# A change to a kernel

A Trainium2 kernel in raw Bass. Each change is traced through the code before it is run; then its result is given, and at the end why.

## The inputs

From the reference program:

~~~python
kernel_name = 'mk_prb_d1_jaxref_r4_a3a1dd'
~~~

The reference program's inputs, by name, type and shape:

~~~text
L0_attn_x: float32 [2, 2048, 256]
L0_attn_Wqk_t: float32 [256, 256]
L0_attn_Wv_t: float32 [256, 256]
L0_attn_Wo_t: float32 [256, 256]
L0_attn_tau_t: float32 [16, 1, 1]
L0_attn_Wqk_c: float32 [256, 256]
L0_attn_Wv_c: float32 [256, 256]
L0_attn_Wo_c: float32 [256, 256]
L0_attn_tau_c: float32 [8, 1, 1]
L0_attn_ln1_w: float32 [256]
L0_attn_ln1_b: float32 [256]
L0_attn_ln2_w: float32 [256]
L0_attn_ln2_b: float32 [256]
L0_attn_gamma1: float32 [256]
L0_attn_gamma2: float32 [256]
L0_ffn_router_W: float32 [256, 8]
L0_ffn_router_b: float32 [8]
L0_ffn_W1: float32 [8, 256, 1024]
L0_ffn_b1: float32 [8, 1024]
L0_ffn_W2: float32 [8, 1024, 256]
L0_ffn_b2: float32 [8, 256]
~~~

## The kernel

This version passes the check below. Parts that the changes do not touch are left out, as marked.

~~~python
from contextlib import ExitStack
import numpy as np
import concourse.bass as bass
from concourse import mybir
F32 = mybir.dt.float32
BF16 = mybir.dt.bfloat16
I32 = mybir.dt.int32
U32 = mybir.dt.uint32
ALU = mybir.AluOpType
# ... lines 10 to 17 stand in the diff
        return
    eng.wait_ge(sem, value)
def apart(eng):
    eng.nop(nofuse=True)
def build(nc, x, Wqk_t, Wv_t, Wo_t, tau_t, Wqk_c, Wv_c, Wo_c, tau_c, ln1_w, ln1_b, ln2_w, ln2_b,
          gamma1, gamma2, router_W, router_b, W1, b1, W2, b2, out):
    NB, S, D = x.shape
    H = tau_t.shape[0]
    CH = tau_c.shape[0]
    DH = D // H
    CD = D // CH
    NE, _, F = W1.shape
    KC = D // P
    FC = F // P
    TOK = NB * S
    TILES = TOK // P
    TB = S // P
    GT = 4
    GROUPS = TILES // GT
    GN = GT * P
    GB = GROUPS // NB
    HC = P // DH
    SLOT_TILES = (TOK - NE) // P + NE
# ... lines 41 to 44 left out
    xt = x.rearrange("b (t p) d -> p (b t) d", p=P)
    outt = out.rearrange("b (t p) d -> p (b t) d", p=P)
# ... lines 47 to 50 left out
    xn_rows = nc.dram_tensor("xn_rows", [P, TILES, D], F32).ap()
    b1_cols = nc.dram_tensor("b1_cols", [NE, P, FC], F32).ap()
    with ExitStack() as ctx:
        def sb(name, shape, dt=F32):
            return ctx.enter_context(nc.sbuf_tensor(name, shape, dt))
        def sem(name):
            return ctx.enter_context(nc.semaphore(name))
        ps = ctx.enter_context(nc.psum_tensor("ps", [P, 8, 512], F32))
        XNW = sb("XNW", [P, 3 * 2 * KC * F])
        XN = XNW[:, 0:TILES * D].rearrange("p (t d) -> p t d", t=TILES)
# ... lines 61 to 65 left out
        YG = Vflat[:, 0:TILES * D].rearrange("p (t d) -> p t d", t=TILES)
        ident = sb("ident", [P, P])
# ... lines 68 to 72 left out
        woc = sb("woc", [P, KC, D])
        wvcT = sb("wvcT", [P, KC, D])
# ... lines 75 to 79 left out
        g2r = sb("g2r", [P, D])
        tau_e = sb("tau_e", [P, NB * H])
        tauc = sb("tauc", [P, KC])
        ones = sb("ones", [P, P])
        blockones = sb("blockones", [P, P])
        diag = sb("diag", [P, CD])
        gate = sb("gate", [P, TILES])
# ... lines 87 to 89 left out
        mv1 = sb("mv1", [P, 2, GT, 2])
        mv2 = sb("mv2", [P, 2, GT, 2])
        st1 = sb("st1", [P, 2, GT, 6])
        ve1 = sb("ve1", [P, 2, GT])
        ve2 = sb("ve2", [P, 2, GT])
        rs1 = sb("rs1", [P, 2, GT])
        rs2 = sb("rs2", [P, 2, GT])
        xg = sb("xg", [P, 2, GT, D])
        work = sb("work", [P, 16640])
        def views(area):
            at = [0]
            def take(shape, dt=F32):
                n = int(np.prod(shape))
                words = n if dt == F32 else n // 2
                v = area[:, at[0]:at[0] + words]
                at[0] += words
                assert at[0] <= area.shape[1], at[0]
                if dt != F32:
                    v = v.bitcast(dt)
                if len(shape) > 1:
                    names = "abcdef"[:len(shape)]
                    v = v.rearrange("p (" + " ".join(names) + ") -> p " + " ".join(names),
                                    **{k: s for k, s in zip(names, shape)})
                return v
            return take
        take = views(Aflat[:, :])
# ... lines 116 to 120 left out
        take = views(work[:, :])
# ... lines 122 to 225 left out
        def fill_v(i, hh):
            nc.gpsimd.tensor_copy(scale[:, hh:hh + 1], tau_e[:, bass.ds(2 * i + hh, 1)]).then_inc(scale_set, 1)
# ... lines 228 to 231 left out
        with nc.Block() as block:
            @block.sync
            def _(sp):
                def load_x(G, par):
                    at_least(sp, xn_ready, G - 1)
                    sp.dma_start(xg[:, par], xt[:, bass.ds(G * GT, GT), :]).then_inc(xload[par], 16)
                def keep(G, par):
                    sp.wait_ge(xn_ready, G + 1)
                    sp.dma_start(XN[:, bass.ds(G * GT, GT), :], xng[:, par]).then_inc(xn_kept[par], 16)
                    sp.dma_start(xn_rows[:, bass.ds(G * GT, GT), :], xng[:, par]).then_inc(xn_kept[par], 16)
# ... lines 242 to 290 left out
            def _(pool):
# ... lines 292 to 323 left out
                def rstd1(G, par):
                    pool.wait_ge(var1_ready, G + 1)
                    nc.gpsimd.tensor_tensor(rs1[:, par], ve1[:, par], nhalf[:, :], ALU.pow).then_inc(rstd1_ready, 1)
# ... lines 327 to 329 left out
                def back(G, par):
                    def step(n):
                        pool.wait_ge(pool_step, 3 + 2 * G + n)
                    rows = slice(0, 64)
                    w = wp[rows, par]
                    pool.wait_ge(w_taken, G + 1)
                    nc.gpsimd.tensor_tensor(wr[rows], wf[rows], w[:, 0], ALU.subtract).then_inc(pool_step, 1)
                    step(1)
                    apart(pool)
                    nc.gpsimd.tensor_copy(w[:, 1], wr[rows]).then_inc(pool_step, 1)
                    step(2)
                    nc.gpsimd.tensor_tensor(w[:, 2], wr[rows], w[:, 1], ALU.subtract).then_inc(w_split, 1)
# ... lines 342 to 354 left out
                pool.wait_ge(v_taken, 2 * GB)
# ... lines 356 to 360 left out
            def _(dve):
                def stats_x(G, par):
                    def step(n):
                        dve.wait_ge(stats1_step, G * 2 + n)
                        apart(dve)
# ... lines 366 to 375 left out
                    nc.vector.tensor_scalar(ve1[:, par], mv1[:, par, :, 1], EPS, None, ALU.add).then_inc(var1_ready, 1)
                def make_xn(G, par):
                    def step(n):
                        dve.wait_ge(stats2_step, G * 2 + n)
                        apart(dve)
# ... lines 381 to 397 left out
                    nc.vector.tensor_scalar(ve2[:, par], mv2[:, par, :, 1], EPS, None, ALU.add).then_inc(var2_ready, 1)
# ... lines 399 to 404 left out
                def back(G, par):
                    dve.wait_ge(q_taken, 2 * G + 2)
                    at_least(dve, q_split, G)
                    nc.vector.tensor_tensor(qr, qf, qp[:, par, 0], ALU.subtract).then_inc(rest_ready, 1)
# ... lines 409 to 411 left out
                    nc.vector.tensor_tensor(qp[:, par, 2], qr, qp[:, par, 1], ALU.subtract).then_inc(q_split, 1)
# ... lines 413 to 427 left out
                nc.vector.tensor_scalar(tau_e[:, :], tau_e[:, :], 2.0 * QK_SCALE, None, ALU.mult).then_inc(scales_made, 1)
# ... lines 429 to 434 left out
                dve.wait_ge(router_done, GROUPS)
                nc.vector.tensor_tensor(lg, ps[:, 2, 0:TILES * NE].rearrange("p (t e) -> p t e", e=NE),
                                        rb.unsqueeze(1).broadcast_to([P, TILES, NE]), ALU.add).then_inc(lg_ready, 1)
                back(GROUPS - 1, 1)
                rows, w = slice(0, 64), wp[0:64, 1]
                dve.wait_ge(w_taken, GROUPS)
                dve.wait_ge(w_split, GROUPS - 1)
                nc.vector.tensor_tensor(wr[rows], wf[rows], w[:, 0], ALU.subtract).then_inc(last_w_step, 1)
                dve.wait_ge(last_w_step, 1)
                nc.vector.tensor_copy(w[:, 1], wr[rows]).then_inc(last_w_step, 1)
                dve.wait_ge(last_w_step, 2)
                nc.vector.tensor_tensor(w[:, 2], wr[rows], w[:, 1], ALU.subtract).then_inc(w_split, 1)
            @block.scalar
            def _(act):
                def group(G, par):
                    for k in range(4):
# ... lines 451 to 455 left out
                        if k < 2:
                            nc.scalar.copy(xnT[:, par, k], ps[:, k]).then_inc(tr_taken, 1)
# ... lines 458 to 461 left out
                    for M in range(KC):
                        act.wait_ge(q_ready, 2 * G + M + 1)
# ... lines 464 to 468 left out
                        nc.scalar.copy(qf[:, M], ps[:, 3 + M]).then_inc(q_taken, 1)
# ... lines 470 to 478 left out
                    nc.scalar.copy(wf[0:64], ps[0:64, 7]).then_inc(w_taken, 1)
# ... lines 480 to 486 left out
                nc.scalar.copy(b1T, ps[:, 0, 0:NE * FC]).then_inc(b1_copied, 1)
                nc.scalar.copy(wvcT[:, :, :], ps[:, 1].rearrange("p (a b) -> p a b", a=KC))
            @block.tensor
            def _(pe):
                def turn(G, par):
                    for k in range(4):
                        src = xng if k < 2 else zg
                        if k == 0:
                            pe.wait_ge(xn_ready, G + 1)
                        if k == 2:
                            pe.wait_ge(z_ready, G + 1)
                        at_least(pe, tr_taken, 4 * G + k - 1)
                        for t in range(GT):
                            last = nc.tensor.transpose(ps[:, k % 2, t * P:(t + 1) * P],
                                                       src[:, par, t, (k % 2) * P:(k % 2 + 1) * P], ident[:, :])
                        last.then_inc(tr_ready, 1)
# ... lines 503 to 541 left out
                pe.wait_ge(tr_taken, 4 * GROUPS)
# ... lines 543 to 558 left out
        PAIRS = NB * H // 2
        STEPS = 2 * TB
        FIRST = PAIRS - SLOT_TILES // 3
        assert SLOT_TILES == 3 * (PAIRS - FIRST)
        SUBS = 10
        TILE_DMAS = 5
        AV, Y, RING = 4, 5, 6
# ... lines 566 to 575 left out
        y_taken = sem("y_taken")
# ... lines 577 to 585 left out
        def plan(i, experts):
            steps = []
            for s in range(STEPS):
# ... lines 589 to 597 left out
                if s == TB + 1:
# ... lines 599 to 603 left out
            for uses in uses_by_step:
                for u in uses:
                    table[u] = k
                    k += 1
            return table
# ... lines 609 to 614 stand in the diff
                def load_stack(i, hh):
                    at_least(sp, logits_ready, 2 * (STEPS * (i - 1) + TB * (hh + 1)))
                    fill_stack(sp, i, hh)
                def load_tile(i, tt):
                    n = 3 * (i - FIRST) + tt
                    at_least(sp, y_taken, n - 2)
                    e = sp.value_load(emap[0:1, bass.ds(n, 1)], min_val=0, max_val=NE - 1)
                    def get(dst, src):
                        sp.dma_start(dst, src).then_inc(tile_loaded[tt], 16)
                    get(xs[:, tt], x_slots[bass.ds(n * P, P), :])
                    get(w1s[:, tt], W1[bass.ds(e, 1)].rearrange("e (c p) f -> p (e c) f", p=P))
                    get(b1s[:, tt], b1_cols[bass.ds(e, 1)].rearrange("e p c -> (e p) c"))
                    get(w2s[:, tt], W2[bass.ds(e, 1)].rearrange("e (c p) n -> p (e c) n", p=P))
                    get(b2s[:, tt], b2[bass.ds(e, 1), :].broadcast_to([P, D]))
                sp.wait_ge(zero_made, 1)
                sp.dma_start(x_slots.rearrange("(k p) d -> p k d", p=P),
                             zero.unsqueeze(1).broadcast_to([P, SLOT_TILES, D])).then_inc(slots_zeroed, 16)
# ... lines 632 to 640 left out
                for par in range(2):
                    sp.wait_ge(parts_stored[par], PART_DMAS * 16 * GROUPS // 2)
# ... lines 643 to 647 left out
                sp.wait_ge(scattered, 16 * TILES)
                for tt in range(3):
                    load_tile(FIRST, tt)
                load_stack(FIRST, 0)
                load_stack(FIRST, 1)
                def ahead(i):
                    load_tile(i + 1, 0)
                    load_stack(i + 1, 0)
                    load_tile(i + 1, 1)
                    load_tile(i + 1, 2)
# ... lines 658 to 663 stand in the diff
                    at_least(pool, av_done, STEPS * (i - 1) + TB * (hh + 1))
                    apart(pool)
                    fill_v(i, hh)
                def store_y(i, tt):
                    n = 3 * (i - FIRST) + tt
                    pool.wait_ge(y_taken, n + 1)
                    pool.dma_start(y_slots[bass.ds(n * P, P), :], ysb[:, tt]).then_inc(y_stored[tt], 16)
                pool.wait_ge(routed, 1)
                pool.wait_ge(slots_zeroed, 16)
                for par in range(2):
                    pool.wait_ge(xn_kept[par], 32 * GROUPS // 2)
                for t in range(TILES):
                    if t == TILES // 2:
                        copy_v(1, 0)
                    nc.gpsimd.indirect_dma_start(x_slots, bass.IndirectOffsetOnAxis(ap=pos_u[:, t:t + 1], axis=0),
                                                 XN[:, t], None).then_inc(scattered, 16)
# ... lines 680 to 691 left out
                for tt in range(3):
                    pool.wait_ge(y_stored[tt], 16 * (PAIRS - FIRST))
            @block.scalar
            def _(act):
                def body(i, route=False):
                    for s in range(STEPS):
                        g = STEPS * i + s
                        if route and s == 2:
                            act.wait_ge(logits_shifted, 1)
                            nc.scalar.activation(ex, lg, ACT.Exp).then_inc(logits_exp, 1)
                        if s % TB == 0:
                            act.wait_ge(scale_set, 2 * i + s // TB + 1)
# ... lines 704 to 715 left out
            def _(dve):
                nc.vector.memset(ps[:, AV], 0.0).then_inc(o_cleared, 1)
                def take_o(i, hh):
                    head = 2 * i + hh
                    dve.wait_ge(av_done, TB * (head + 1))
                    nc.vector.tensor_copy(osb[:, hh], ps[:, AV]).then_inc(o_copied, 1)
                def norm(i, experts, use, hh, shift):
# ... lines 723 to 727 left out
                    nc.vector.reciprocal(r, t4[:, :, :, DH]).then_inc(rec_ready, 1)
# ... lines 729 to 733 left out
                def body(i, experts):
                    uses = plan(i, experts)
                    use = use_numbers(uses)
                    for s in range(STEPS):
# ... lines 738 to 741 left out
                        for u in uses[s]:
# ... lines 743 to 748 left out
                            if kind == "x":
                                nc.vector.tensor_copy(xsT[:, a, b], ps[:, bank(i, k), 0:P]).then_inc(ring_taken, 1)
                            else:
                                nc.vector.tensor_scalar(hT[:, b], ps[:, bank(i, k), 0:P], b1s[:, a, b:b + 1], 0.0,
                                                        ALU.add, ALU.max).then_inc(ring_taken, 1)
                        if experts and s < 3 * SUBS and s % SUBS == SUBS - 1:
                            tt = s // SUBS
                            dve.wait_ge(y_ready, 3 * (i - FIRST) + tt + 1)
                            at_least(dve, y_stored[tt], 16 * (i - FIRST))
                            nc.vector.tensor_tensor(ysb[:, tt], ps[:, Y, 0:D], b2s[:, tt], ALU.add).then_inc(y_taken, 1)
                n = [0]
                def mark(ins):
                    n[0] += 1
                    ins.then_inc(dve_route_step, 1)
                    dve.wait_ge(dve_route_step, n[0])
# ... lines 764 to 770 left out
                nc.vector.tensor_tensor(lg, lg, over_experts(mx), ALU.subtract).then_inc(logits_shifted, 1)
# ... lines 772 to 822 left out
            def _(pe):
# ... lines 824 to 853 left out
                def body(i, experts, last_one=False, route=False):
                    uses = plan(i, experts)
                    use = use_numbers(uses)
                    for s in range(STEPS):
# ... lines 858 to 867 left out
                        sub, tt = s % SUBS, s // SUBS
                        for u in uses[s]:
# ... lines 870 to 874 left out
                            elif kind == "x":
                                if b == 0:
                                    pe.wait_ge(tile_loaded[a], 16 * TILE_DMAS * (i - FIRST + 1))
                                nc.tensor.transpose(ps[:, bank(i, k), 0:P], xs[:, a, b * P:(b + 1) * P],
                                                    ident[:, :]).then_inc(ring_ready, 1)
# ... lines 880 to 886 left out
                        if experts and tt < 3 and sub >= 2:
                            c = sub - 2
                            pe.wait_ge(ring_taken, ring_base(i, experts) + use[("h", tt, c)] + 1)
                            if c == 0:
                                at_least(pe, y_taken, 3 * (i - FIRST) + tt)
                            ins = nc.tensor.matmul(ps[:, Y, 0:D], hT[:, c], w2s[:, tt, c],
                                                   start=(c == 0), stop=(c == FC - 1))
                            if c == FC - 1:
                                ins.then_inc(y_ready, 1)
# ... lines 896 to 899 left out
                with pe.Fori(1, FIRST) as i:
                    body(i, False)
                body(FIRST, True)
                with pe.Fori(FIRST + 1, PAIRS - 1) as i:
                    body(i, True)
                body(PAIRS - 1, True, True)
                at_least(pe, ring_taken, ring_base(PAIRS, True) - 1)
                turn_o(PAIRS, 0, 1, -1)
        take = views(work[:, :])
        At = take([2, GT, D])
        AT = take([2, KC, GN])
# ... lines 911 to 932 stand in the diff
        wo_ready = sem("wo_ready")
        x1_ready = sem("x1_ready")
        c_step = sem("c_step")
# ... lines 936 to 988 stand in the diff
                    b, t0 = G // GB, (G % GB) * GT
                    if not isinstance(G, int) or G >= 2:
                        act.wait_ge(ring3_ready, 4 * G - 8)
                    for t in range(GT):
                        last = nc.scalar.copy(
                            At[:, par, t].rearrange("p (h d) -> p h d", h=H),
                            A[:, bass.ds(b * H, H), bass.ds(t0 + t, 1)].rearrange("p h t d -> p (h t) d"))
                    last.then_inc(at_copied, 1)
                def take_at(G, par):
                    for c in range(KC):
                        act.wait_ge(ring3_ready, use_a(G) + c + 1)
                        if c == 0:
                            at_least(act, wo_ready, 2 * (G - 1))
                        nc.scalar.copy(AT[:, par, c], ps[:, c]).then_inc(ring3_taken, 1)
                def take_a2(G, par):
# ... lines 1004 to 1035 stand in the diff
            @block.vector
# ... lines 1037 to 1043 stand in the diff
                    for k in range(2):
                        dve.wait_ge(wo_ready, 2 * G + k + 1)
                        xv = XN[:, bass.ds(G * GT + 2 * k, 2)]
                        nc.vector.tensor_tensor(xv, ps[:, 2 + k].rearrange("p (t d) -> p t d", t=2), xv,
                                                ALU.add).then_inc(x1_ready, 1)
# ... lines 1049 to 1055 stand in the diff
                        last = nc.vector.bn_aggr(mv1[:, par, t], st1[:, par, t])
# ... lines 1057 to 1145 stand in the diff
            @block.tensor
            def _(pe):
                def attn_out(G, par):
                    pe.wait_ge(at_copied, G + 1)
                    for c in range(KC):
                        at_least(pe, ring3_taken, use_a(G) + c - 1)
                        for t in range(GT):
                            last = nc.tensor.transpose(ps[:, c, t * P:(t + 1) * P], At[:, par, t, c * P:(c + 1) * P],
                                                       ident[:, :])
                        last.then_inc(ring3_ready, 1)
                    pe.wait_ge(ring3_taken, use_a(G) + 2)
                    for k in range(2):
                        at_least(pe, x1_ready, 2 * (G - 1) + k + 1)
                        for t in range(2):
                            for c in range(KC):
                                last = nc.tensor.matmul(ps[:, 2 + k, t * D:(t + 1) * D],
                                                        AT[:, par, c, (2 * k + t) * P:(2 * k + t + 1) * P], wo[:, c],
                                                        start=(c == 0), stop=(c == KC - 1))
                        last.then_inc(wo_ready, 1)
                def gram_of(G, par):
                    b = G // GB
                    pe.wait_ge(a2_ready, G + 1)
                    for c in range(KC):
                        pe.wait_ge(ring3_taken, use_a2(G) + c - 1)
                        for t in range(GT):
# ... lines 1171 to 1227 stand in the diff
                    for k in range(2):
                        at_least(pe, fin_taken, 2 * (G - 2) + k + 1)
                        for t in range(2):
                            for c in range(KC):
                                last = nc.tensor.matmul(ps[:, FIN[par] + k, t * D:(t + 1) * D],
                                                        a2s[:, par, c, (2 * k + t) * P:(2 * k + t + 1) * P],
# ... lines 1234 to 1242 stand in the diff
        "tau_t": "L0_attn_tau_t", "Wqk_c": "L0_attn_Wqk_c", "Wv_c": "L0_attn_Wv_c", "Wo_c": "L0_attn_Wo_c",
        "tau_c": "L0_attn_tau_c", "ln1_w": "L0_attn_ln1_w", "ln1_b": "L0_attn_ln1_b", "ln2_w": "L0_attn_ln2_w",
        "ln2_b": "L0_attn_ln2_b", "gamma1": "L0_attn_gamma1", "gamma2": "L0_attn_gamma2",
        "router_W": "L0_ffn_router_W", "router_b": "L0_ffn_router_b", "W1": "L0_ffn_W1", "b1": "L0_ffn_b1",
        "W2": "L0_ffn_W2", "b2": "L0_ffn_b2"}
# ... lines 1248 to 1262 left out
~~~

## The check

Each version is built for the chip and then run in the instruction-level simulator with its race detector on. The run must end, and the outputs must be finite and agree with the reference within bounds. A version can fail by a data race, a semaphore race, a deadlock, NaN or inf, wrong values, a read of memory that it has not written, or a refusal by the build. The simulator fills memory that was never written with NaN and refuses most reads of bytes that still belong to an earlier tile.

## Change 1, to the kernel above

~~~diff
--- before.py
+++ after.py
@@ -10,8 +10,6 @@
 ACT = mybir.ActivationFunctionType
 AX = mybir.AxisListType
 P = 128
-ALG_P = 10
-FIN = (2, 6)
 EPS = 1e-5
 def at_least(eng, sem, value):
     if isinstance(value, int) and value <= 0:
@@ -609,6 +607,8 @@
         def bank(i, k):
             first = 0 if isinstance(i, int) and i == 0 else 1
             return RING + (first + k) % 2
+        x_again = [sem("x_again0"), sem("x_again1")]
+        xn_back = sem("xn_back")
         with nc.Block() as block:
             @block.sync
             def _(sp):
@@ -658,6 +658,13 @@
                     load_stack(i + 1, 1)
                 with sp.Fori(FIRST, PAIRS - 1) as i:
                     ahead(i)
+                for G in (0, 1):
+                    sp.dma_start(xg[:, G], xt[:, G * GT:(G + 1) * GT, :]).then_inc(x_again[G], 16)
+                for tt, groups in ((0, (0, 1, 6, 7)), (1, (2, 3)), (2, (4, 5))):
+                    sp.wait_ge(y_taken, 3 * (PAIRS - 1 - FIRST) + tt + 1)
+                    for G in groups:
+                        at = slice(G * GT, (G + 1) * GT)
+                        sp.dma_start(XN[:, at], xn_rows[:, at]).then_inc(xn_back, 16)
             @block.gpsimd
             def _(pool):
                 def copy_v(i, hh):
@@ -911,22 +918,23 @@
         a2g = take([2, GT, D])
         a2T = take([KC, TOK])
         a2s = At.rearrange("p g t (c n) -> p g (t c n)", c=KC).rearrange("p g (c n) -> p g c n", c=KC)
-        og = a2g
         take_m = views(XN_REST)
         gram = take_m([NB, KC, D])
         t1 = take_m([NB, KC, D])
         rr = take_m([NB, KC, D])
         mb = take_m([NB, KC, D])
-        pblk = take([NB * KC, P])
-        dd = take([NB * KC, CD])
-        dm = take([NB * KC, CD])
-        ll = take([NB * KC, CD])
-        c4 = take([3, NB * KC])
+        pblk = take([NB, KC, P])
+        dd = take([NB, KC, CD])
+        dm = take([NB, KC, CD])
+        ll = take([NB, KC, CD])
+        c4 = take([NB, 3, KC])
+        T_BANK, D_BANK, R_BANK, M_BANK = (6, 5), (7, 7), (4, 4), (6, 5)
+        FIN = (2, 0)
         def use_a(G):
             return 0 if isinstance(G, int) and G == 0 else 4 * G - 2
         def use_a2(G):
             return 4 * G + 2 if isinstance(G, int) and G == GROUPS - 1 else 4 * G + 4
-        gathered = sem("gathered")
+        gathered = [sem("gathered0"), sem("gathered1")]
         at_copied = sem("at_copied")
         ring3_ready = sem("ring3_ready")
         ring3_taken = sem("ring3_taken")
@@ -936,53 +944,63 @@
         var3_ready = sem("var3_ready")
         rstd3_ready = sem("rstd3_ready")
         a2_ready = sem("a2_ready")
+        expert_added = sem("expert_added")
+        x_added = sem("x_added")
         gram_cleared = sem("gram_cleared")
         gram_done = sem("gram_done")
         gram_copied = sem("gram_copied")
-        alg_pe = sem("alg_pe")
-        alg_dve = sem("alg_dve")
+        corner_turned = sem("corner_turned")
+        t_ready = sem("t_ready")
+        t_copied = sem("t_copied")
+        dots_ready = sem("dots_ready")
+        own_ready = sem("own_ready")
+        norms_ready = sem("norms_ready")
+        alg_step = sem("alg_step")
+        alg_shifted = sem("alg_shifted")
         alg_exp = sem("alg_exp")
+        p_ready = sem("p_ready")
+        r_ready = sem("r_ready")
+        r_copied = sem("r_copied")
+        m_ready = sem("m_ready")
+        mb_ready = sem("mb_ready")
         staged = sem("staged")
         fin_ready = sem("fin_ready")
         fin_taken = sem("fin_taken")
-        sum_ready = sem("sum_ready")
-        x_again = [sem("x_again0"), sem("x_again1")]
-        out_stored = [sem("out_stored0"), sem("out_stored1")]
-        f_step = sem("f_step")
-        xn_back = [sem("xn_back0"), sem("xn_back1")]
+        out_stored = sem("out_stored")
         with nc.Block() as block:
             @block.sync
             def _(sp):
                 def load(G, par):
-                    at_least(sp, sum_ready, G - 1)
+                    sp.wait_ge(x_added, G - 1)
                     sp.dma_start(xg[:, par], xt[:, bass.ds(G * GT, GT), :]).then_inc(x_again[par], 16)
-                def store(G, par):
-                    sp.wait_ge(sum_ready, G + 1)
-                    sp.dma_start(outt[:, bass.ds(G * GT, GT), :], og[:, par]).then_inc(out_stored[par], 16)
-                for b in range(NB):
-                    sp.dma_start(XN[:, b * TB:(b + 1) * TB], xn_rows[:, b * TB:(b + 1) * TB]).then_inc(xn_back[b], 16)
-                load(0, 0)
-                load(1, 1)
-                with sp.Fori(0, GROUPS // 2 - 1) as it:
+                def store(G):
+                    sp.wait_ge(fin_taken, 2 * G + 2)
+                    sp.dma_start(outt[:, bass.ds(G * GT, GT), :], XN[:, bass.ds(G * GT, GT)]).then_inc(out_stored, 16)
+                with sp.Fori(1, GROUPS // 2) as it:
                     for par in range(2):
-                        G = 2 * it + par
-                        store(G, par)
-                        load(G + 2, par)
-                store(GROUPS - 2, 0)
-                store(GROUPS - 1, 1)
-                for par in range(2):
-                    sp.wait_ge(out_stored[par], 16 * GROUPS // 2)
+                        load(2 * it + par, par)
+                with sp.Fori(0, GROUPS) as G:
+                    store(G)
+                sp.wait_ge(out_stored, 16 * GROUPS)
             @block.gpsimd
             def _(pool):
                 def rstd(G, par):
                     pool.wait_ge(var3_ready, G + 1)
                     nc.gpsimd.tensor_tensor(rs1[:, par], ve1[:, par], nhalf[:, :], ALU.pow).then_inc(rstd3_ready, 1)
+                def add_x(G, par):
+                    pool.wait_ge(expert_added, G + 1)
+                    pool.wait_ge(x_again[par], 16 * (G // 2) + 16)
+                    xv = XN[:, G * GT:(G + 1) * GT]
+                    nc.gpsimd.tensor_tensor(xv, xv, xg[:, par], ALU.add).then_inc(x_added, 1)
                 for G in range(GROUPS):
                     rstd(G, G % 2)
                     for t in range(G * GT, (G + 1) * GT):
                         nc.gpsimd.indirect_dma_start(YG[:, t], None, y_slots,
                                                      bass.IndirectOffsetOnAxis(ap=pos_u[:, t:t + 1], axis=0)
-                                                     ).then_inc(gathered, 16)
+                                                     ).then_inc(gathered[G % 2], 16)
+                    if G > 0:
+                        add_x(G - 1, (G - 1) % 2)
+                add_x(GROUPS - 1, 1)
             @block.scalar
             def _(act):
                 def stage_a(G, par):
@@ -1004,32 +1022,47 @@
                     for c in range(KC):
                         act.wait_ge(ring3_ready, use_a2(G) + c + 1)
                         nc.scalar.copy(a2T[:, c, bass.ds(G * GN, GN)], ps[:, c]).then_inc(ring3_taken, 1)
-                stage_a(0, 0)
-                take_at(0, 0)
                 def turn(G, par):
                     stage_a(G + 1, 1 - par)
                     take_at(G + 1, 1 - par)
                     take_a2(G, par)
+                def take_gram(b):
+                    act.wait_ge(gram_done, GB * (b + 1))
+                    bank = ps[:, 4 + b].rearrange("p (c n) -> p c n", c=KC)
+                    nc.scalar.copy(gram[:, b], bank).then_inc(gram_copied, 1)
+                    act.wait_ge(corner_turned, b + 1)
+                    nc.scalar.copy(gram[:, b, 1, 0:P], bank[:, 1, 0:P]).then_inc(gram_copied, 1)
+                def take_t(b):
+                    act.wait_ge(t_ready, b + 1)
+                    nc.scalar.copy(t1[:, b].rearrange("p c n -> p (c n)"), ps[:, T_BANK[b]]).then_inc(t_copied, 1)
+                def exp_of(b):
+                    act.wait_ge(alg_shifted, b + 1)
+                    nc.scalar.activation(ll[:, b], ll[:, b], ACT.Exp).then_inc(alg_exp, 1)
+                def take_r(b):
+                    act.wait_ge(r_ready, b + 1)
+                    nc.scalar.copy(rr[:, b].rearrange("p c n -> p (c n)"), ps[:, R_BANK[b]]).then_inc(r_copied, 1)
+                def stage_f(G, par):
+                    at_least(act, fin_ready, 2 * (G - 1))
+                    nc.scalar.copy(a2s[:, par], a2T[:, :, bass.ds(G * GN, GN)]).then_inc(staged, 1)
+                stage_a(0, 0)
+                take_at(0, 0)
                 turn(0, 0)
                 turn(1, 1)
                 with act.Fori(1, GROUPS // 2 - 1) as it:
                     for par in range(2):
                         turn(2 * it + par, par)
+                take_gram(0)
+                take_t(0)
                 turn(GROUPS - 2, 0)
                 take_a2(GROUPS - 1, 1)
-                act.wait_ge(gram_done, GROUPS)
-                nc.scalar.copy(gram.rearrange("p b c n -> p b (c n)"), ps[:, 4:6]).then_inc(gram_copied, 1)
-                act.wait_ge(alg_pe, 1)
-                nc.scalar.copy(t1.rearrange("p b c n -> p b (c n)"), ps[:, 6:8]).then_inc(gram_copied, 1)
-                act.wait_ge(alg_exp, 1)
-                nc.scalar.activation(ll, ll, ACT.Exp).then_inc(gram_copied, 1)
-                act.wait_ge(alg_pe, 4)
-                nc.scalar.copy(rr.rearrange("p b c n -> p b (c n)"), ps[:, 6:8]).then_inc(gram_copied, 1)
-                def stage_f(G, par):
-                    at_least(act, fin_ready, 2 * (G - 1))
-                    nc.scalar.copy(a2s[:, par], a2T[:, :, bass.ds(G * GN, GN)]).then_inc(staged, 1)
+                take_gram(1)
+                exp_of(0)
+                take_t(1)
+                take_r(0)
                 stage_f(0, 0)
                 stage_f(1, 1)
+                exp_of(1)
+                take_r(1)
                 with act.Fori(1, GROUPS // 2) as it:
                     for par in range(2):
                         stage_f(2 * it + par, par)
@@ -1037,7 +1070,17 @@
             def _(dve):
                 nc.vector.memset(pblk, 0.0)
                 nc.vector.memset(ps[:, 4:6], 0.0).then_inc(gram_cleared, 1)
-                def normed(G, par):
+                rows = [P, GT, D]
+                def tile(v, G, t):
+                    return v[:, bass.ds(G * GT + t, 1)].rearrange("p a d -> p (a d)")
+                def add_expert(G, par):
+                    dve.wait_ge(gathered[par], 16 * GT * (G // 2) + 16 * GT)
+                    for t in range(GT):
+                        last = nc.vector.scalar_tensor_tensor(tile(XN, G, t), tile(YG, G, t),
+                                                              gate[:, bass.ds(G * GT + t, 1)], tile(XN, G, t),
+                                                              ALU.mult, ALU.add)
+                    last.then_inc(expert_added, 1)
+                def normed(G, par, first=False):
                     def step(n):
                         dve.wait_ge(c_step, 4 * G + n)
                         apart(dve)
@@ -1049,7 +1092,7 @@
                     dve.wait_ge(x1_ready, 2 * G + 2)
                     apart(dve)
                     for t in range(GT):
-                        last = nc.vector.bn_stats(st1[:, par, t], XN[:, bass.ds(G * GT + t, 1)].rearrange("p a d -> p (a d)"))
+                        last = nc.vector.bn_stats(st1[:, par, t], tile(XN, G, t))
                     last.then_inc(c_step, 1)
                     step(1)
                     for t in range(GT):
@@ -1057,89 +1100,89 @@
                     last.then_inc(c_step, 1)
                     step(2)
                     nc.vector.tensor_scalar(ve1[:, par], mv1[:, par, :, 1], EPS, None, ALU.add).then_inc(var3_ready, 1)
+                    if not first:
+                        add_expert(G - 1, 1 - par)
                     dve.wait_ge(rstd3_ready, G + 1)
                     at_least(dve, gram_done, G - 1)
                     for t in range(GT):
-                        last = nc.vector.tensor_scalar(a2g[:, par, t], XN[:, bass.ds(G * GT + t, 1)].rearrange("p a d -> p (a d)"),
-                                                       mv1[:, par, t, 0:1], rs1[:, par, t:t + 1],
-                                                       ALU.subtract, ALU.mult)
+                        last = nc.vector.tensor_scalar(a2g[:, par, t], tile(XN, G, t), mv1[:, par, t, 0:1],
+                                                       rs1[:, par, t:t + 1], ALU.subtract, ALU.mult)
                     last.then_inc(c_step, 1)
                     step(3)
-                    rows = [P, GT, D]
                     nc.vector.tensor_tensor(a2g[:, par], a2g[:, par], l2w[:, :].unsqueeze(1).broadcast_to(rows),
                                             ALU.mult).then_inc(c_step, 1)
                     step(4)
                     nc.vector.tensor_tensor(a2g[:, par], a2g[:, par], l2b[:, :].unsqueeze(1).broadcast_to(rows),
                                             ALU.add).then_inc(a2_ready, 1)
-                for b in range(NB):
-                    dve.wait_ge(xn_back[b], 16)
-                for G in (0, 1):
-                    normed(G, G)
-                with dve.Fori(1, GROUPS // 2) as it:
-                    for par in range(2):
-                        normed(2 * it + par, par)
-                BK = NB * KC
                 n = [0]
                 def mark(ins):
                     n[0] += 1
-                    ins.then_inc(alg_dve, 1)
-                    dve.wait_ge(alg_dve, n[0])
+                    ins.then_inc(alg_step, 1)
+                    dve.wait_ge(alg_step, n[0])
                 def wide(v):
-                    return v.unsqueeze(2).broadcast_to([P, BK, CD])
-                dots = ps[:, 0].rearrange("p (k c) -> p k c", k=BK)
-                dve.wait_ge(alg_pe, 2)
-                for r in range(P // CD):
-                    q = slice(r * CD, (r + 1) * CD)
-                    last = nc.vector.tensor_copy(dd[q], dots[q, :, q])
-                mark(last)
-                mark(nc.vector.tensor_tensor(dm, dd, diag[:, :].unsqueeze(1).broadcast_to([P, BK, CD]), ALU.mult))
-                mark(nc.vector.tensor_reduce(c4[:, 0], dm, AX.X, ALU.add))
-                dve.wait_ge(alg_pe, 3)
-                mark(nc.vector.scalar_tensor_tensor(ll, dd, 2.0, ps[:, 1, 0:BK * CD].rearrange("p (k c) -> p k c", k=BK),
-                                                    ALU.mult, ALU.subtract))
-                mark(nc.vector.tensor_tensor(ll, ll, wide(c4[:, 0]), ALU.subtract))
-                for b in range(NB):
-                    for c in range(KC):
-                        last = nc.vector.tensor_scalar(ll[:, b * KC + c], ll[:, b * KC + c], tauc[:, c:c + 1], None, ALU.mult)
-                mark(last)
-                mark(nc.vector.tensor_reduce(c4[:, 1], ll, AX.X, ALU.max))
-                nc.vector.tensor_tensor(ll, ll, wide(c4[:, 1]), ALU.subtract).then_inc(alg_exp, 1)
-                dve.wait_ge(gram_copied, 3)
-                mark(nc.vector.tensor_reduce(c4[:, 2], ll, AX.X, ALU.add))
-                mark(nc.vector.reciprocal(c4[:, 2], c4[:, 2]))
-                for r in range(P // CD):
-                    q = slice(r * CD, (r + 1) * CD)
-                    last = nc.vector.tensor_tensor(pblk[q, :, q], ll[q], c4[q, 2].unsqueeze(2).broadcast_to([CD, BK, CD]),
-                                                   ALU.mult)
-                mark(last)
-                PB = n[0]
-                assert PB == ALG_P, PB
-                dve.wait_ge(alg_pe, 5)
-                mark(nc.vector.tensor_tensor(mb.rearrange("p b c n -> p (b c) n"),
-                                             ps[:, 2:4].rearrange("p b (c n) -> p (b c) n", c=KC),
-                                             g2r[:, :].unsqueeze(1).broadcast_to([P, BK, D]), ALU.mult))
+                    return v.unsqueeze(2).broadcast_to([P, KC, CD])
+                def own_dots(b):
+                    dots = ps[:, D_BANK[b], 0:KC * P].rearrange("p (k c) -> p k c", k=KC)
+                    dve.wait_ge(dots_ready, b + 1)
+                    for r in range(P // CD):
+                        q = slice(r * CD, (r + 1) * CD)
+                        last = nc.vector.tensor_copy(dd[q, b], dots[q, :, q])
+                    mark(last)
+                    nc.vector.tensor_tensor(dm[:, b], dd[:, b], diag[:, :].unsqueeze(1).broadcast_to([P, KC, CD]),
+                                            ALU.mult).then_inc(own_ready, 1)
+                    dve.wait_ge(own_ready, b + 1)
+                    mark(nc.vector.tensor_reduce(c4[:, b, 0], dm[:, b], AX.X, ALU.add))
+                def shifted_logits(b):
+                    l = ll[:, b]
+                    dve.wait_ge(norms_ready, b + 1)
+                    mark(nc.vector.scalar_tensor_tensor(
+                        l, dd[:, b], 2.0, ps[:, D_BANK[b], KC * P:KC * (P + CD)].rearrange("p (k c) -> p k c", k=KC),
+                        ALU.mult, ALU.subtract))
+                    mark(nc.vector.tensor_tensor(l, l, wide(c4[:, b, 0]), ALU.subtract))
+                    mark(nc.vector.tensor_tensor(l, l, wide(tauc[:, :]), ALU.mult))
+                    mark(nc.vector.tensor_reduce(c4[:, b, 1], l, AX.X, ALU.max))
+                    nc.vector.tensor_tensor(l, l, wide(c4[:, b, 1]), ALU.subtract).then_inc(alg_shifted, 1)
+                def probabilities(b):
+                    l = ll[:, b]
+                    dve.wait_ge(alg_exp, b + 1)
+                    mark(nc.vector.tensor_reduce(c4[:, b, 2], l, AX.X, ALU.add))
+                    mark(nc.vector.reciprocal(c4[:, b, 2], c4[:, b, 2]))
+                    for r in range(P // CD):
+                        q = slice(r * CD, (r + 1) * CD)
+                        last = nc.vector.tensor_tensor(pblk[q, b, :, q], l[q],
+                                                       c4[q, b, 2].unsqueeze(2).broadcast_to([CD, KC, CD]), ALU.mult)
+                    last.then_inc(p_ready, 1)
+                def fold(b):
+                    dve.wait_ge(m_ready, b + 1)
+                    nc.vector.tensor_tensor(mb[:, b], ps[:, M_BANK[b]].rearrange("p (c n) -> p c n", c=KC),
+                                            g2r[:, :].unsqueeze(1).broadcast_to([P, KC, D]), ALU.mult
+                                            ).then_inc(mb_ready, 1)
                 def final(G, par):
-                    def step(k):
-                        dve.wait_ge(f_step, G + k)
-                    at_least(dve, out_stored[par], 16 * (G // 2))
                     for k in range(2):
                         dve.wait_ge(fin_ready, 2 * G + k + 1)
-                        last = nc.vector.tensor_tensor(og[:, par, 2 * k:2 * k + 2],
-                                                       ps[:, FIN[par] + k].rearrange("p (t d) -> p t d", t=2),
-                                                       XN[:, bass.ds(G * GT + 2 * k, 2)], ALU.add)
-                        last.then_inc(fin_taken, 1)
-                    dve.wait_ge(x_again[par], 16 * (G // 2) + 16)
-                    dve.wait_ge(fin_taken, 2 * G + 2)
-                    nc.vector.tensor_tensor(og[:, par], og[:, par], xg[:, par], ALU.add).then_inc(f_step, 1)
-                    step(1)
-                    for t in range(GT):
-                        yv = YG[:, bass.ds(G * GT + t, 1)].rearrange("p a d -> p (a d)")
-                        last = nc.vector.scalar_tensor_tensor(og[:, par, t], yv, gate[:, bass.ds(G * GT + t, 1)],
-                                                              og[:, par, t], ALU.mult, ALU.add)
-                    last.then_inc(sum_ready, 1)
-                dve.wait_ge(gathered, 16 * TILES)
-                for G in (0, 1):
-                    final(G, G)
+                        xv = XN[:, bass.ds(G * GT + 2 * k, 2)]
+                        nc.vector.tensor_tensor(xv, ps[:, FIN[par] + k].rearrange("p (t d) -> p t d", t=2), xv,
+                                                ALU.add).then_inc(fin_taken, 1)
+                dve.wait_ge(xn_back, 16 * GROUPS)
+                normed(0, 0, first=True)
+                normed(1, 1)
+                with dve.Fori(1, GROUPS // 2 - 1) as it:
+                    for par in range(2):
+                        normed(2 * it + par, par)
+                normed(GROUPS - 2, 0)
+                own_dots(0)
+                normed(GROUPS - 1, 1)
+                shifted_logits(0)
+                add_expert(GROUPS - 1, 1)
+                probabilities(0)
+                own_dots(1)
+                fold(0)
+                shifted_logits(1)
+                probabilities(1)
+                dve.wait_ge(x_added, GROUPS)
+                final(0, 0)
+                final(1, 1)
+                fold(1)
                 with dve.Fori(1, GROUPS // 2) as it:
                     for par in range(2):
                         final(2 * it + par, par)
@@ -1171,57 +1214,52 @@
                             last = nc.tensor.transpose(ps[:, c, t * P:(t + 1) * P], a2g[:, par, t, c * P:(c + 1) * P],
                                                        ident[:, :])
                         last.then_inc(ring3_ready, 1)
+                    bank = ps[:, bass.ds(4 + b, 1)]
                     for t in range(GT):
-                        for M in range(KC):
-                            last = nc.tensor.matmul(ps[:, bass.ds(4 + b, 1), M * D:(M + 1) * D].rearrange("p a n -> p (a n)"),
-                                                    a2g[:, par, t, M * P:(M + 1) * P], a2g[:, par, t],
-                                                    start=False, stop=False, skip_group_check=True)
+                        nc.tensor.matmul(bank[:, :, 0:D].rearrange("p a n -> p (a n)"),
+                                         a2g[:, par, t, 0:P], a2g[:, par, t],
+                                         start=False, stop=False, skip_group_check=True)
+                        last = nc.tensor.matmul(bank[:, :, D + P:2 * D].rearrange("p a n -> p (a n)"),
+                                                a2g[:, par, t, P:D], a2g[:, par, t, P:D],
+                                                start=False, stop=False, skip_group_check=True)
                     last.then_inc(gram_done, 1)
-                pe.wait_ge(gram_cleared, 1)
-                attn_out(0, 0)
-                def turn(G, par):
-                    attn_out(G + 1, 1 - par)
-                    gram_of(G, par)
-                turn(0, 0)
-                turn(1, 1)
-                with pe.Fori(1, GROUPS // 2 - 1) as it:
-                    for par in range(2):
-                        turn(2 * it + par, par)
-                turn(GROUPS - 2, 0)
-                gram_of(GROUPS - 1, 1)
-                pe.wait_ge(gram_copied, 1)
-                for b in range(NB):
+                def corner(b):
+                    pe.wait_ge(gram_copied, 2 * b + 1)
+                    nc.tensor.transpose(ps[:, 4 + b, D:D + P], gram[:, b, 0, P:D], ident[:, :]).then_inc(corner_turned, 1)
+                def product_t(b):
+                    pe.wait_ge(gram_copied, 2 * b + 2)
                     for M in range(KC):
                         for c in range(KC):
-                            last = nc.tensor.matmul(ps[:, 6 + b, M * D:(M + 1) * D], gram[:, b, c, M * P:(M + 1) * P],
+                            last = nc.tensor.matmul(ps[:, T_BANK[b], M * D:(M + 1) * D], gram[:, b, c, M * P:(M + 1) * P],
                                                     wqkc[:, c], start=(c == 0), stop=(c == KC - 1))
-                last.then_inc(alg_pe, 1)
-                pe.wait_ge(gram_copied, 2)
-                pe.wait_ge(ring3_taken, 4 * GROUPS)
-                for b in range(NB):
+                    last.then_inc(t_ready, 1)
+                def product_dots(b):
+                    pe.wait_ge(t_copied, b + 1)
+                    at_least(pe, alg_shifted, b)
                     for M in range(KC):
                         for c in range(KC):
-                            last = nc.tensor.matmul(ps[:, 0, (b * KC + M) * P:(b * KC + M + 1) * P],
+                            last = nc.tensor.matmul(ps[:, D_BANK[b], M * P:(M + 1) * P],
                                                     wqkc[:, c, M * P:(M + 1) * P], t1[:, b, c, M * P:(M + 1) * P],
                                                     start=(c == 0), stop=(c == KC - 1))
-                last.then_inc(alg_pe, 1)
-                pe.wait_ge(alg_dve, 2)
-                nc.tensor.matmul(ps[:, 1, 0:NB * KC * CD], blockones[:, :], dm.rearrange("p k c -> p (k c)"),
-                                 start=True, stop=True).then_inc(alg_pe, 1)
-                pe.wait_ge(alg_dve, ALG_P)
-                for b in range(NB):
+                    last.then_inc(dots_ready, 1)
+                def product_norms(b):
+                    pe.wait_ge(own_ready, b + 1)
+                    nc.tensor.matmul(ps[:, D_BANK[b], KC * P:KC * (P + CD)], blockones[:, :],
+                                     dm[:, b].rearrange("p k c -> p (k c)"), start=True, stop=True).then_inc(norms_ready, 1)
+                def product_r(b):
+                    pe.wait_ge(p_ready, b + 1)
+                    at_least(pe, r_copied, b)
                     for c in range(KC):
-                        last = nc.tensor.matmul(ps[:, 6 + b, c * D:(c + 1) * D], pblk[:, b * KC + c], woc[:, c],
+                        last = nc.tensor.matmul(ps[:, R_BANK[b], c * D:(c + 1) * D], pblk[:, b, c], woc[:, c],
                                                 start=True, stop=True)
-                last.then_inc(alg_pe, 1)
-                pe.wait_ge(gram_copied, 4)
-                for b in range(NB):
+                    last.then_inc(r_ready, 1)
+                def product_m(b):
+                    pe.wait_ge(r_copied, b + 1)
                     for k in range(KC):
                         for d in range(KC):
-                            last = nc.tensor.matmul(ps[:, 2 + b, k * D:(k + 1) * D], wvcT[:, d, k * P:(k + 1) * P],
+                            last = nc.tensor.matmul(ps[:, M_BANK[b], k * D:(k + 1) * D], wvcT[:, d, k * P:(k + 1) * P],
                                                     rr[:, b, d], start=(d == 0), stop=(d == KC - 1))
-                last.then_inc(alg_pe, 1)
-                pe.wait_ge(alg_dve, ALG_P + 1)
+                    last.then_inc(m_ready, 1)
                 def finals(G, par):
                     b = G // GB
                     pe.wait_ge(staged, G + 1)
@@ -1234,9 +1272,40 @@
                                                         mb[:, bass.ds(b, 1), c].rearrange("p a n -> p (a n)"),
                                                         start=(c == 0), stop=(c == KC - 1))
                         last.then_inc(fin_ready, 1)
-                for G in (0, 1):
-                    finals(G, G)
-                with pe.Fori(1, GROUPS // 2) as it:
+                def turn(G, par):
+                    attn_out(G + 1, 1 - par)
+                    gram_of(G, par)
+                pe.wait_ge(gram_cleared, 1)
+                attn_out(0, 0)
+                turn(0, 0)
+                turn(1, 1)
+                with pe.Fori(1, GROUPS // 2 - 1) as it:
+                    for par in range(2):
+                        turn(2 * it + par, par)
+                corner(0)
+                product_t(0)
+                attn_out(GROUPS - 1, 1)
+                product_dots(0)
+                gram_of(GROUPS - 2, 0)
+                product_norms(0)
+                gram_of(GROUPS - 1, 1)
+                corner(1)
+                product_t(1)
+                product_r(0)
+                product_dots(1)
+                product_m(0)
+                product_norms(1)
+                pe.wait_ge(ring3_taken, 4 * GROUPS)
+                pe.wait_ge(mb_ready, 1)
+                finals(0, 0)
+                product_r(1)
+                finals(1, 1)
+                product_m(1)
+                with pe.Fori(1, GROUPS // NB // 2) as it:
+                    for par in range(2):
+                        finals(2 * it + par, par)
+                pe.wait_ge(mb_ready, 2)
+                with pe.Fori(GROUPS // NB // 2, GROUPS // 2) as it:
                     for par in range(2):
                         finals(2 * it + par, par)
 _INS = {"x": "L0_attn_x", "Wqk_t": "L0_attn_Wqk_t", "Wv_t": "L0_attn_Wv_t", "Wo_t": "L0_attn_Wo_t",
~~~

### Trace

1. The diff in order.
 - Module constants `ALG_P`, `FIN` go; `FIN = (2, 0)` appears in `build`.
 - Block 2: `x_again`, `xn_back` created; sync prefetches `xg[:, 0]`, `xg[:, 1]` and reloads XN by group behind `y_taken`.
 - Block 3 views: `og` dropped; `pblk`, `dd`, `dm`, `ll`, `c4` split by b; bank tables T (6,5), D (7,7), R (4,4), M (6,5).
 - Semaphores: `gathered` becomes two, `alg_pe`/`alg_dve` become about fifteen.
 - Sync: loads G=2..7, stores from XN. Pool: `add_x`, split gathers. Scalar: per-b copies. Vector: `add_expert`, per-b algebra, `final` in place. Tensor: half of the Gram matrix's lower triangle replaced by `corner`, products interleaved with the last groups.

2. Sizes. The bank views (four 128-wide blocks in one bank, b from 0 to 1) and the group list 0..7 fit KC=2, D=256, NB=2, GROUPS=8, GB=4, TILES=32. The new small views hold the same word counts as before, so `take` does not grow. Old names: no printed use of `ALG_P`, `og`, `alg_pe` or `f_step` survives.

3. Does the early XN reload overwrite live weights? XN is words 0..8191 of XNW, one group 1024 words. With F=1024, w1s tile tt would be words 2048tt..2048tt+2047 (groups 2tt, 2tt+1), and w2s tile 0 words 6144..8191 (groups 6, 7). The tuples `(0, (0, 1, 6, 7)), (1, (2, 3)), (2, (4, 5))` are this layout; the defining lines are left out. The wait is `y_taken` ≥ 36+tt+1 when PAIRS-FIRST is 13; the y matmul of that tile is last in PE order, reaches DVE through `y_ready`, then `y_taken`. The last count is 39, the total. `xn_rows` is complete: pool waits `xn_kept`, then scatters, and sync waits `scattered`.

4. `xn_back`: eight DMAs on one semaphore, waited only at `16 * GROUPS` = 128, the full sum, so no partial count can satisfy it. `out_stored` is likewise waited only at 128.

5. `x_again[par]`: G=0 and 1 come from block 2. `load(2)` waits `x_added` ≥ 1, after pool waited for 16 and consumed xg[0]; then 32 is awaited for G=2. At G=7 load waits 6, so group 5 was added. One DMA is in flight per semaphore, and the xg slot is free.

6. `gathered[G % 2]`: could group G+2's gathers fill group G's count? Pool iteration G+1 ends with `add_x(G)`, which waits `expert_added` ≥ G+1, and DVE increments that after `gathered[par]` reached 64*(G//2)+64. Gathers of G+2 come after. For it=1, par=0: `add_expert(1, 1)` waits 64; par=1: `add_expert(2, 0)` waits 128. Correct.
 The circle rstd → gather → add_x: DVE signals `var3_ready` before `add_expert(G-1)`, whose gathers came in the previous pool iteration. It advances.

7. XN in place: `add_expert(G-1)` follows `normed(G-1)`, where step(3) waited for the a2g read. Pool adds x after `expert_added`. `final` follows `x_added` ≥ 8. Store G waits `fin_taken` 2G+2. The sum x1 + gate*y + x + fin has the same four terms.

8. Gram. Matmul 1 writes columns 0..255 with rows 0..127; matmul 2 writes 384..511, the lower-right block. Columns 256..383 hold the memset zeros, so `take_gram`'s first copy reads defined data. `corner` transposes `gram[:, b, 0, P:D]` into 256..383, which is G01 transposed = G10; the second copy puts it at `gram[:, b, 1, 0:P]`. Counts: b=0 waits 1 then 2; b=1 waits 3 then 4; Scalar gives two each. The two overlapping Scalar writes are separated by `corner_turned`, itself behind `gram_copied`.
 `start=False` over zero memory gives the same result with bits set or clear, as the Trainium skill's PSUM page says for a zero seed. Does a starting matmul clear bank 5's bits during groups 4..7? Before `gram_of(7)`, PE starts groups only in banks 4, 6, 7 and 0..3. No.

9. Banks afterwards. T(0) in 6, read by `take_t(0)`; M(0) in 6 comes after PE waited `t_copied` 1. T(1) in 5 follows `gram_copied` 4. R(0) in 4 follows both copies of gram 0. R(1) waits `r_copied` 1. M(1) in 5 follows `t_copied` 2. D(1) in 7 waits `alg_shifted` 1, after DVE's last read of D(0). Norms occupy columns 256..256+2*CD of bank 7, after `own_ready`, which follows the marked copies. No engine pair meets in a bank.

10. `FIN`: finals(0) writes banks 2, 3, read last by `normed(7)`; PE waited `a2_ready` 8 in `gram_of(7)`. Finals(1) writes 0, 1 after `ring3_taken` 32, so all ring copies are done. G=2 waits `fin_taken` 1 and 2.

11. Deadlock walk at the tail. PE: corner(0), T0, attn_out(7), dots0, gram(6), norms0, gram(7), corner(1), T1, R0, dots1, M0, norms1, finals0, R1, finals1, M1. Scalar: gram0, t0, turn(6), a2(7), gram1, exp0, t1, r0, f0, f1, exp1, r1. DVE: normed6, own0, normed7, logits0, expert7, prob0, own1, fold0, logits1, prob1, final0, final1, fold1.
 attn_out(7) needs stage_a(7), after t0: T0 was issued. norms0 needs own0: dots0 precedes. prob0 needs exp0, behind gram1 and corner(1): PE reaches it without prob0. dots1 needs t1: T1 precedes. fold0 needs M0, which needs r0, which needs R0. prob1 needs exp1 behind f0, f1, which wait for nothing. finals0 needs fold0. R1 needs prob1, M1 needs r1. fold1 follows final1, whose finals precede M1. finals 2, 3 use mb[0]; 4..7 follow `mb_ready` 2. No cycle.

12. Stage copies: is a2T ordered for `stage_f(0)` on Scalar itself? Scalar waited `r_ready` 1, and PE had waited `ring3_taken` 30 in `gram_of(7)`, covering groups 0..6. Group 7 is staged after `fin_ready`, behind the 32 wait. a2s aliases At, whose last transposes were seen through `ring3_ready`.

13. Operands. `wide(tauc[:, :])` is [P, KC, CD], the same per-c scaling. `c4[q, b, 2]` is marked before use. `add_x` has SBUF operands only on Pool. `fold` and `final` take one PSUM input each. `mark` totals are DVE-only, and each wait is at its running count.

14. The riskiest access is the XN reload under the last expert tiles, closed by `sp.wait_ge(y_taken, 3 * (PAIRS - 1 - FIRST) + tt + 1)`. The left-out weight layout and the enlarged semaphore count are the residue. The forecast is a pass.

Verdict before the run: it passes the check (chance of passing: 82 in 100).

### Result

The version passed the check.

## Why change 1 passed

A near version failed with a data race:

~~~text
PsumBankConflict: PSUM bank conflict (core 0): PE WRITE(ps) and the earlier Activation READ(ps) both use PSUM bank 4, partitions 0-31, and nothing orders them: the earlier instruction is Activation instruction #1195 and engine PE is only synchronized with Activation instructions through #1194.
Prior Instruction I-6333 : ACT TensorCopy out=[dt.float32@XNW_set+8576:[[12288, 128], [1, 128]]] in=[dt.float32@ps_set+2432:[[4096, 128], [1, 128]]] 
[cut]
~~~

From that version to this one:

~~~diff
--- before.py
+++ after.py
@@ -1030,6 +1030,5 @@
                     act.wait_ge(gram_done, GB * (b + 1))
                     bank = ps[:, 4 + b].rearrange("p (c n) -> p c n", c=KC)
-                    nc.scalar.copy(gram[:, b, 0], bank[:, 0]).then_inc(gram_copied, 1)
-                    nc.scalar.copy(gram[:, b, 1, P:D], bank[:, 1, P:D])
+                    nc.scalar.copy(gram[:, b], bank).then_inc(gram_copied, 1)
                     act.wait_ge(corner_turned, b + 1)
                     nc.scalar.copy(gram[:, b, 1, 0:P], bank[:, 1, 0:P]).then_inc(gram_copied, 1)
~~~

A place that breaks easily is bank `4 + b`, where Scalar evacuates the Gram matrix and `corner(b)` then writes columns 256 to 383 of the same bank. In the passing version one instruction, `nc.scalar.copy(gram[:, b], bank).then_inc(gram_copied, 1)`, reads all 512 columns. `pe.wait_ge(gram_copied, 2 * b + 1)` therefore covers every read of the bank before the transpose.

The near version put that increment on the copy of `bank[:, 0]`, and the following copy of `bank[:, 1, P:D]` carried none. The message names that second copy: `ps` offset 2432 is 4*512 + 384, and `XNW` offset 8576 is 8192 + 384, which is `gram[:, 0, 1, P:D]`. The PE instruction is not printed; it is likely the transpose in `corner(0)`, which needed only the count 1. PE was synchronized through Activation #1194 and the unsignalled read is #1195.

The columns read (384 to 511) and written (256 to 383) are disjoint, so the conflict is one of bank and quadrant. The rule stands in the message and in the Trainium skill's PSUM page, which has two engines on one bank and quadrant collide even at different addresses. The second copy back, into `gram[:, b, 1, 0:P]`, is ordered by `corner_turned`, and `product_t` waits for `2 * b + 2`.

On a chip. No chip run of this version is shown, and a pass in the simulator leaves that open.

The trace in hindsight. The forecast was right. Step 8 decided it: its counts 1, 2 for b=0 and 3, 4 for b=1 recount correctly, and it puts `corner` behind `gram_copied`. Step 9 carries the bank order on to R and T. Step 3 rested on the left-out weight layout in `XNW`; the pass shows no conflict there in the simulator, and the message's row of 12288 words agrees with F=1024. Step 14 named that reload as the riskiest access, while the near version's run shows the hand-over of the Gram bank to be at least as fragile. The doubt about the larger semaphore count is settled for the build only.

To carry over. When one PSUM evacuation is split into several copies, or a PE write into the same bank is added behind it, check that the count PE waits for covers the last read of that bank, even where the columns are disjoint.
